# A change to a kernel

A Trainium2 kernel in raw Bass. Each change is traced through the code before it is run; then its result is given, and at the end why.

## The inputs

From the reference program:

~~~python
kernel_name = 'mk_recurrent_d1_jaxref_r8_5aaa19'
_drawn_inputs = setup_inputs
def setup_inputs(seed: int=0):
    np.random.seed(seed)
    _w = jnp.asarray
    def _L0_attn_setup():
        import jax, jax.numpy as jnp
        import numpy as np
        KEY_DIM = 128
        SCALE = KEY_DIM ** (-0.5)
        key = jax.random.key(seed)
        k1, k2, k3, k4 = jax.random.split(key, 4)
        B, S, E = (4, 256, 128)
        x = jax.random.normal(k1, (B, S, E), dtype=jnp.float32)
        WQ = jax.random.normal(k2, (KEY_DIM, E), dtype=jnp.float32) * E ** (-0.5)
        WK = jax.random.normal(k3, (KEY_DIM, E), dtype=jnp.float32) * E ** (-0.5)
        WV = jax.random.normal(k4, (KEY_DIM, E), dtype=jnp.float32) * E ** (-0.5)
        return {'x': x, 'WQ': WQ, 'WK': WK, 'WV': WV}
    _L0_attn_in = _L0_attn_setup()
    def _L0_ffn_setup():
        import jax, jax.numpy as jnp
        import numpy as np
        EPS = 1e-06
        N_EXPERTS = 8
        def _rms_norm(x, scale, eps=EPS):
            mean_sq = jnp.mean(x.astype(jnp.float32) ** 2, axis=-1, keepdims=True)
            s = scale.astype(jnp.float32) * jax.lax.rsqrt(mean_sq + eps)
            return x * s.astype(x.dtype)
        def _dist2(x, y):
            nx = jnp.sum(x ** 2, axis=-1)[..., :, None]
            ny = jnp.sum(y ** 2, axis=-1)[..., None, :]
            return nx + ny - 2.0 * (x @ y.T)
        key = jax.random.key(seed)
        ks = jax.random.split(key, 5)
        dim, hidden, E = (128, 256, N_EXPERTS)
        x = jax.random.normal(ks[0], (4, 256, dim), dtype=jnp.float32)
        scale = jnp.ones((dim,), dtype=jnp.float32)
        centroids = jax.random.normal(ks[1], (E, dim), dtype=jnp.float32)
        up_w = jax.random.normal(ks[2], (E, dim, hidden * 2), dtype=jnp.float32) * dim ** (-0.5)
        down_w = jax.random.normal(ks[3], (E, hidden, dim), dtype=jnp.float32) * hidden ** (-0.5)
        return {'x': x, 'scale': scale, 'centroids': centroids, 'up_w': up_w, 'down_w': down_w}
    _L0_ffn_in = _L0_ffn_setup()
    _d = {'L0_attn_x': _L0_attn_in['x'], 'L0_attn_WQ': _L0_attn_in['WQ'], 'L0_attn_WK': _L0_attn_in['WK'], 'L0_attn_WV': _L0_attn_in['WV'], 'L0_ffn_scale': _L0_ffn_in['scale'], 'L0_ffn_centroids': _L0_ffn_in['centroids'], 'L0_ffn_up_w': _L0_ffn_in['up_w'], 'L0_ffn_down_w': _L0_ffn_in['down_w']}
    _x0 = _d['L0_attn_x']
    _d['L0_attn_x'] = jax.random.normal(jax.random.fold_in(jax.random.key(seed), 1), (4, 512, 128), dtype=_x0.dtype)
    del _x0
    return _d
def setup_inputs(seed=0):
    import zlib
    import numpy as np
    out = dict(_drawn_inputs(seed))
    spreads = {'L0_ffn_scale': (1.0, 0.2)}
    factors = {}
    for name, (base, spread) in spreads.items():
        noise = np.random.default_rng([zlib.crc32(name.encode()), seed]).standard_normal(out[name].shape)
        drawn = base * np.exp(spread * noise) if base else spread * noise
        out[name] = jnp.asarray(drawn.astype(out[name].dtype))
    for name, factor in factors.items():
        out[name] = (out[name] * factor).astype(out[name].dtype)
    return out
~~~

## The kernel

This version passes the check below. Parts that the changes do not touch are left out, as marked.

~~~python
import concourse.bass as bass
from concourse import mybir
from contextlib import ExitStack
F32 = mybir.dt.float32
BF16 = mybir.dt.bfloat16
I32 = mybir.dt.int32
ALU = mybir.AluOpType
ACT = mybir.ActivationFunctionType
AX = mybir.AxisListType
P = 128
MASKED = -1e30
MAX_FLOOR = -1e29
LN_EPS = 1e-5
RMS_EPS = 1e-6
def build(nc, x_in, wq_in, wk_in, wv_in, scale_in, cent_in, up_in, down_in, out, xf_dram, gate_dram):
    B, S, D = x_in.shape
    E = cent_in.shape[0]
    H = down_in.shape[1]
    H2 = 2 * H
    T = B * S
    NT = T // P
    TB = S // P
    HC = H // P
    PAIRS = NT + E - 1
    PAIR_COLS = -(-PAIRS // 4) * 4
    LAG = E - 1
    SCALE = float(D) ** -0.5
# ... lines 28 to 34 left out
    with ExitStack() as ctx:
        def sb(name, shape, dt=F32):
            return ctx.enter_context(nc.sbuf_tensor(name, shape, dt))
        def sem(name):
            return ctx.enter_context(nc.semaphore(name))
        bank = [ctx.enter_context(nc.psum_tensor(f"bank{n}", [P, 512], F32)) for n in range(8)]
        x = sb("x", [P, NT, D])
        wq, wk, wv = sb("wq", [P, D]), sb("wk", [P, D]), sb("wv", [P, D])
        cent = sb("cent", [E, D])
        scale = sb("scale", [P, 1])
# ... lines 45 to 50 stand in the diff
        ones_bf = sb("ones_bf", [P, P], BF16)
        ones = sb("ones", [P, P])
        lane_no = sb("lane_no", [P, P, NT], BF16)
# ... lines 54 to 57 left out
        pair_no = sb("pair_no", [P, PAIR_COLS, E])
        pair_expert = sb("pair_expert", [P, PAIR_COLS, E])
# ... lines 60 to 62 left out
        st = {n: sb("st_" + n, [P, NT]) for n in
              ("sum", "dif", "m2", "mean", "dsq", "ssq", "var", "inv", "rms2")}
        rad = sb("rad", [P, 2, NT])
# ... lines 66 to 71 stand in the diff
        wvT = sb("wvT", [P, D])
        zT = sb("zT", [P, T])
        pen = sb("pen", [P, 2, S])
        prob = sb("prob", [P, 3, S])
        row_max = sb("row_max", [P, NT])
        neg_max = sb("neg_max", [P, NT])
        row_sum = sb("row_sum", [P, NT])
        row_inv = sb("row_inv", [P, NT])
        probT = sb("probT", [P, 2, TB, S])
        mixT = sb("mixT", [P, 2, S])
# ... lines 82 to 89 stand in the diff
        onehot = sb("onehot", [P, E, NT], BF16)
        run = sb("run", [P, E + 1])
        run_i = sb("run_i", [P, 2, E], I32)
        run_tiles, used, pairs_of, pairs_end = (sb(n, [P, E]) for n in ("run_tiles", "used", "pairs_of", "pairs_end"))
        pairs_start = sb("pairs_start", [P, E])
        place = sb("place", [P, NT], I32)
        place_lane, place_tile = sb("place_lane", [P, NT], I32), sb("place_tile", [P, NT], I32)
# ... lines 97 to 102 left out
        ended = sb("ended", [P, PAIR_COLS, E])
        expert_f = sb("expert_f", [P, PAIR_COLS])
        chosen = sb("chosen", [P, PAIR_COLS, E])
        chosen_run = sb("chosen_run", [P, PAIR_COLS, 3, E])
        pair_run = sb("pair_run", [P, PAIR_COLS, 3])
        tile_f = sb("tile_f", [P, PAIR_COLS])
# ... lines 109 to 118 left out
        mixed = sb("mixed", [P, NT, D])
        gate = sb("gate", [P, NT, D])
        gate_tok = sb("gate_tok", [P, NT, D])
# ... lines 122 to 127 stand in the diff
        stat_step, rad_ready, root_ready, stats_ready = (
            sem(n) for n in ("stat_step", "rad_ready", "root_ready", "stats_ready"))
        xn_ready, xf_ready = sem("xn_ready"), sem("xf_ready")
        xf_stored = [sem(f"xf_stored{b}") for b in range(B)]
# ... lines 132 to 138 stand in the diff
            sem(n) for n in ("score_psum", "pen_ready", "masked_ready", "max_ready", "prob_ready"))
        probT_psum, probT_ready = sem("probT_psum"), sem("probT_ready")
        mixT_psum, mixT_ready = sem("mixT_psum"), sem("mixT_ready")
        attn_psum, attn_ready, row_inv_ready = sem("attn_psum"), sem("attn_ready"), sem("row_inv_ready")
        route_step, onehot_ready, rank_psum = sem("route_step"), sem("onehot_ready"), sem("rank_psum")
        hot_ready, order_psum, order_ready, pairs_ready = (
            sem(n) for n in ("hot_ready", "order_psum", "order_ready", "pairs_ready"))
        gathered = [sem(f"gathered{t}") for t in range(NT)]
        scattered = sem("scattered")
        mixed_begun = sem("mixed_begun")
        rowsT_psum, rowsT_ready, up_cur_ready, up_psum, silu_ready, hidT_ready = (
            sem(n) for n in ("rowsT_psum", "rowsT_ready", "up_cur_ready", "up_psum", "silu_ready", "hidT_ready"))
        down_psum, mixed_ready, gate_ready = sem("down_psum"), sem("mixed_ready"), sem("gate_ready")
        gates_loaded = [sem(f"gates_loaded{b}") for b in range(B)]
        prod_ready, fin_ready, stored = sem("prod_ready"), sem("fin_ready"), sem("stored")
        xnT_bank = bank[0:4]
        zT_bank = [bank[4], bank[5], bank[6], bank[4]]
        route_bank = bank[7]
        dist_ps = route_bank[:, 0:NT * 16].rearrange("p (i c) -> p i c", c=16)
        norm_ps = route_bank[:, 256:256 + E]
        rank_ps = route_bank[:, 0:E * NT]
        count_ps = route_bank[:, E * NT:2 * E * NT]
        order_ps = route_bank[:, 256:256 + 2 * NT]
        score_bank = bank[0:3]
        probT_bank = bank[3:5]
        mixT_bank, attn_bank = bank[5], bank[6]
# ... lines 165 to 175 stand in the diff
            return 0 <= p < PAIRS
        def load_numbers(eng, table, name, c, per_pair, most):
            regs = [eng.alloc_register(f"{name}{c * CHUNK + i // per_pair}_{i % per_pair}")
# ... lines 179 to 185 left out
        def _(sp):
            for b in range(B):
                sp.dma_start(x[:, b * TB:(b + 1) * TB, :], x_tiles[:, b * TB:(b + 1) * TB, :]
                             ).then_inc(x_loaded[b], 16)
            sp.dma_start(wq[:, :], wq_in).then_inc(qk_loaded, 16)
            sp.dma_start(wk[:, :], wk_in).then_inc(qk_loaded, 16)
# ... lines 192 to 197 stand in the diff
                         down_in.rearrange("e (c p) d -> p e c d", p=P)).then_inc(down_loaded, 16)
            for b in range(B):
                sp.wait_ge(xf_ready, (b + 1) * (TB + 1))
                sp.dma_start(xf_tiles[:, b * TB:(b + 1) * TB, :], xf[:, b * TB:(b + 1) * TB, :]
                             ).then_inc(xf_stored[b], 16)
            sp.wait_ge(scattered, 16 * NT)
            for b in range(B):
                sp.dma_start(gate_tok[:, b * TB:(b + 1) * TB, :], gate_tiles[:, b * TB:(b + 1) * TB, :]
                             ).then_inc(gates_loaded[b], 16)
            for b in range(B):
                sp.wait_ge(fin_ready, b + 1)
                sp.dma_start(out_tiles[:, b * TB:(b + 1) * TB, :], fin[:, b * TB:(b + 1) * TB, :]
                             ).then_inc(stored, 16)
            sp.wait_ge(stored, 16 * B)
        @block.gpsimd
        def _(pool):
# ... lines 214 to 222 left out
            g.affine_select(out=ident_bf[:, :], in_=ident_bf[:, :], compare_op=ALU.not_equal, fill=1.0,
                            base=0, pattern=[[-1, P]], channel_multiplier=1).then_inc(ident_made, 1)
# ... lines 225 to 231 left out
            g.memset(run[:, 0:1], 0.0).then_inc(consts_made, 1)
            def count(dst, pattern, base, lanes):
                g.iota(dst, pattern=pattern, base=base, channel_multiplier=lanes,
# ... lines 235 to 238 left out
            count(token_no[:, :, 0:1], [[P, NT]], 0, 0)
            count(token_no[:, :, 1:2], [[0, NT]], 0, 1)
# ... lines 241 to 249 stand in the diff
                              root[:, 1, b * TB:(b + 1) * TB].unsqueeze(2)).then_inc(xf_ready, 1)
            for b in range(B):
# ... lines 252 to 269 left out
        def _(act):
# ... lines 271 to 273 left out
            def copy_z(b):
                act.wait_ge(zT_psum, b + 1)
                a.activation(zT[:, b * S:(b + 1) * S], zT_bank[b][:, :], ACT.Copy).then_inc(zT_ready[b], 1)
            def copy_probT(n):
                b, q = divmod(n, TB)
                act.wait_ge(probT_psum, n + 1)
                if q == 0 and b >= 2:
                    act.wait_ge(mixT_psum, b - 1)
                a.activation(probT[:, b % 2, 0:q + 1, q * P:(q + 1) * P],
                                     probT_bank[n % 2][:, 0:width(q)].rearrange("p (j c) -> p j c", c=P),
                                     ACT.Copy).then_inc(probT_ready, 1)
            def copy_mix(b):
                act.wait_ge(mixT_psum, b + 1)
                if b >= 2:
                    act.wait_ge(attn_psum, b - 1)
                a.activation(mixT[:, b % 2, :], mixT_bank[:, :], ACT.Copy).then_inc(mixT_ready, 1)
# ... lines 290 to 294 left out
            load_table(ACT.Exp)
            act.wait_ge(weights_psum, 3)
            act.wait_ge(small_loaded, 32)
            a.activation(centT_scaled[:, :], bank[6][:, 0:E], ACT.Identity, bias=0.0,
                         scale=scale[:, 0:1]).then_inc(weights_ready, 1)
            a.activation(centT_sq[:, :], bank[6][:, 0:E], ACT.Square).then_inc(weights_ready, 1)
            a.activation(qk[:, :], bank[4][:, 0:D], ACT.Copy).then_inc(weights_ready, 1)
            a.activation(wvT[:, :], bank[5][:, 0:D], ACT.Copy).then_inc(weights_ready, 1)
# ... lines 303 to 328 stand in the diff
                    c = (n + TB) // TB
                    act.wait_ge(rowsT_psum, c + 1)
                    a.activation(rowsT[:, c * TB:(c + 1) * TB, :], rowsT_bank[c % 2][:, :].rearrange("p (i c) -> p i c", c=P),
                                 ACT.Identity, bias=0.0, scale=scale[:, 0:1]).then_inc(rowsT_ready, 1)
                t = n
                if exists(t):
                    act.wait_ge(up_psum, t + 1)
                    if t >= 2:
                        act.wait_ge(hidT_ready, t - 1)
                    a.activation(silu_g[:, t % 2, :, :], up_bank[t % 2][:, H:H2].rearrange("p (c i) -> p c i", c=HC),
                                 ACT.Silu).then_inc(silu_ready, 1)
                t = n - GATE_LAG
# ... lines 341 to 360 stand in the diff
                    last = v.bn_stats(bn[:, i, :], x[:, i, :])
                if b == B - 1:
                    link(last)
            def statistics():
                s_ = {n: t[:, :] for n, t in st.items()}
                mean_e, m2_e, mean_o, m2_o = (bn[:, :, c] for c in (1, 2, 4, 5))
                v.tensor_tensor(s_["sum"], mean_e, mean_o, ALU.add)
                v.tensor_tensor(s_["m2"], m2_e, m2_o, ALU.add)
                link(v.tensor_tensor(s_["dif"], mean_e, mean_o, ALU.subtract))
                link(v.tensor_tensor(s_["dsq"], s_["dif"], s_["dif"], ALU.mult))
                link(v.scalar_tensor_tensor(out=s_["ssq"], in0=s_["dsq"], scalar=D / 4, in1=s_["m2"],
# ... lines 372 to 376 left out
                v.tensor_scalar(rad[:, 1, :], s_["dif"], RMS_EPS, None, ALU.add).then_inc(rad_ready, 1)
                link(v.tensor_scalar(s_["mean"], s_["sum"], 0.5, None, ALU.mult))
            def normalise():
                dve.wait_ge(root_ready, 1)
                link(v.reciprocal(rroot[:, :, :], root[:, :, :]))
                v.tensor_tensor(st["rms2"][:, :], rroot[:, 1, :], rroot[:, 1, :], ALU.mult).then_inc(stats_ready, 1)
                for i in range(NT):
                    v.tensor_scalar(xn[:, i, :], x[:, i, :], st["mean"][:, i:i + 1], rroot[:, 0, i:i + 1],
                                    ALU.subtract, ALU.mult).then_inc(xn_ready, 1)
            for b in range(B):
                moments(b)
            statistics()
            normalise()
            def over_tiles(ap):
# ... lines 391 to 408 stand in the diff
                                ).then_inc(onehot_ready, 1)
            def place_tokens():
# ... lines 411 to 426 stand in the diff
                                lane_no[:, :, :], ALU.is_equal).then_inc(hot_ready, 1)
                link(v.tensor_tensor(hot_tile[:, :, :], place_tile[:, :].unsqueeze(2).broadcast_to([P, NT, NT]),
                                     tile_no[:, :, :], ALU.is_equal))
                v.tensor_tensor(hot_val[:, :, :, :], hot_tile[:, :, :].unsqueeze(2).broadcast_to([P, NT, 2, NT]),
                                token_no[:, :, :].unsqueeze(3).broadcast_to([P, NT, 2, NT]), ALU.mult
                                ).then_inc(hot_ready, 1)
            def read_order():
                dve.wait_ge(order_psum, 1)
# ... lines 435 to 488 stand in the diff
            def finish_attention(b):
                tiles = slice(b * TB, (b + 1) * TB)
                dve.wait_ge(prob_ready, (b + 1) * TB)
                v.reciprocal(row_inv[:, tiles], row_sum[:, tiles]).then_inc(row_inv_ready, 1)
                dve.wait_ge(row_inv_ready, b + 1)
                dve.wait_ge(attn_psum, b + 1)
# ... lines 495 to 515 stand in the diff
                if exists(t):
                    if t % CHUNK == 0:
                        numbers = load_numbers(dve, pair_numbers, "number", t // CHUNK, 3,
                                               [NT - 1, (E - 1) * H2, (E - 1) * H])
                        tiles.extend(numbers[0::3])
# ... lines 521 to 527 left out
                if exists(t):
# ... lines 529 to 531 left out
                    v.tensor_tensor(hidT[:, t % 3, :, :], up_bank[t % 2][:, 0:H].rearrange("p (c i) -> p c i", c=HC),
                                    silu_g[:, t % 2, :, :], ALU.mult).then_inc(hidT_ready, 1)
                t = n - 2
                if exists(t):
                    dve.wait_ge(down_psum, t + 1)
                    dve.wait_ge(mixed_begun, min(t, NT - 1) + 1)
                    if t >= 1:
                        dve.wait_ge(mixed_ready, t)
# ... lines 540 to 555 stand in the diff
            def keep_busy(turns):
                with pe.Fori(0, turns) as _:
# ... lines 558 to 564 left out
            m.matmul(bank[4][:, 0:D], wq[:, :], wk[:, :], start=True, stop=True).then_inc(weights_psum, 1)
            pe.wait_ge(v_loaded, 16)
            m.transpose(bank[5][:, 0:D], wv[:, :], ident[:, :]).then_inc(weights_psum, 1)
            keep_busy(4)
            def transpose_tokens(b):
                for i in range(TB):
                    pe.wait_ge(xn_ready, b * TB + i + 1)
                    last = m.transpose(xnT_bank[b][:, i * P:(i + 1) * P], xn[:, b * TB + i, :], ident[:, :])
                last.then_inc(xnT_psum, 1)
            def project_queries(b):
                pe.wait_ge(xnT_ready, b + 1)
                if b == 0:
                    pe.wait_ge(weights_ready, 4)
                if b == 3:
                    pe.wait_ge(zT_ready[0], 1)
                m.matmul(zT_bank[b][:, :], qk[:, :], xnT[:, b * S:(b + 1) * S], start=True, stop=True
                         ).then_inc(zT_psum, 1)
            def distances(b):
                pe.wait_ge(xnT_ready, b + 1)
# ... lines 584 to 608 stand in the diff
                m.matmul(rank_ps, not_before[:, :], hot, start=True, stop=True)
                m.matmul(count_ps, ones_bf[:, :], hot, start=True, stop=True).then_inc(rank_psum, 1)
            def invert_order():
                pe.wait_ge(hot_ready, 2)
                for i in range(NT):
                    last = m.matmul(order_ps, hot_lane[:, :, i], hot_val[:, i, :, :].rearrange("p c a -> p (c a)"),
                                    start=(i == 0), stop=(i == NT - 1))
                last.then_inc(order_psum, 1)
            def scores(n):
                b, q = divmod(n, TB)
                w = width(q)
                if n >= 3:
                    pe.wait_ge(masked_ready, n - 2)
                if q == 0:
                    pe.wait_ge(zT_ready[b], 1)
                m.matmul(score_bank[n % 3][:, 0:w], zT[:, n * P:(n + 1) * P], xnT[:, b * S:b * S + w],
                         start=True, stop=False)
                m.matmul(score_bank[n % 3][:, w - P:w], ident_bf[:, :], causal[:, :], start=False, stop=True
                         ).then_inc(score_psum, 1)
            def transpose_prob(n):
                pe.wait_ge(prob_ready, n + 1)
                if n >= 2:
                    pe.wait_ge(probT_ready, n - 1)
                for j in range(n % TB + 1):
                    last = m.transpose(probT_bank[n % 2][:, j * P:(j + 1) * P], prob[:, n % 3, j * P:(j + 1) * P],
                                       ident[:, :])
                last.then_inc(probT_psum, 1)
            def mix_tokens(b):
                pe.wait_ge(probT_ready, (b + 1) * TB)
                if b >= 1:
                    pe.wait_ge(mixT_ready, b)
                for j in range(TB):
                    last = m.matmul(mixT_bank[:, j * P:S], xn[:, b * TB + j, :], probT[:, b % 2, j, j * P:S],
                                    start=(j == 0), stop=(j == TB - 1))
                last.then_inc(mixT_psum, 1)
            def project_values(b):
                pe.wait_ge(mixT_ready, b + 1)
                if b >= 1:
                    pe.wait_ge(attn_ready, b)
                for i in range(TB):
# ... lines 649 to 671 stand in the diff
                    c = (n + TB) // TB
                    if c >= 2:
                        pe.wait_ge(rowsT_ready, c - 1)
                    for i in range(TB):
                        pe.wait_ge(gathered[c * TB + i], 16)
                        last = m.transpose(rowsT_bank[c % 2][:, i * P:(i + 1) * P], rows[:, c * TB + i, 0:D], ident[:, :])
                    last.then_inc(rowsT_psum, 1)
                t = n
                if exists(t):
                    pe.wait_ge(rowsT_ready, min(t, NT - 1) // TB + 1)
                    pe.wait_ge(up_cur_ready, t + 1)
                    if t >= 2:
                        pe.wait_ge(hidT_ready, t - 1)
                    for c in range(H2 // P):
# ... lines 686 to 691 stand in the diff
                    tiles.extend(numbers[0::3])
                    down_starts.extend(numbers[2::3])
# ... lines 694 to 700 stand in the diff
                                        down[:, bass.ds(down_starts[t] + c * D, D)], start=(c == 0), stop=(c == HC - 1))
# ... lines 702 to 709 stand in the diff
    import numpy as _np
    import concourse.bacc as _bacc
# ... lines 712 to 726 left out
~~~

## The check

Each version is built for the chip and then run in the instruction-level simulator with its race detector on. The run must end, and the outputs must be finite and agree with the reference within bounds. A version can fail by a data race, a semaphore race, a deadlock, NaN or inf, wrong values, a read of memory that it has not written, or a refusal by the build. The simulator fills memory that was never written with NaN and refuses most reads of bytes that still belong to an earlier tile.

## Change 1, to the kernel above

~~~diff
--- before.py
+++ after.py
@@ -45,6 +45,7 @@
         up = sb("up", [P, E * H2])
         down = sb("down", [P, E * HC * D])
         ident = sb("ident", [P, P])
+        scale_row = sb("scale_row", [P, D])
         ident_bf = sb("ident_bf", [P, P], BF16)
         causal = sb("causal", [P, P], BF16)
         not_before = sb("not_before", [P, P], BF16)
@@ -66,6 +67,7 @@
         root = sb("root", [P, 2, NT])
         rroot = sb("rroot", [P, 2, NT])
         xn = sb("xn", [P, NT, D])
+        xs = sb("xs", [P, NT, D])
         xf = sb("xf", [P, NT, ROW])
         xnT = sb("xnT", [P, T])
         qk = sb("qk", [P, D])
@@ -82,8 +84,8 @@
         attn = sb("attn", [P, NT, D])
         centT_scaled = sb("centT_scaled", [P, E])
         centT_sq = sb("centT_sq", [P, E])
-        sqT = sb("sqT", [P, T])
-        nx = sb("nx", [P, NT])
+        xs_sq = sb("xs_sq", [P, 4, D])
+        xs_norm, nx = sb("xs_norm", [P, NT]), sb("nx", [P, NT])
         rt = {n: sb("rt_" + n, [P, E, NT]) for n in
               ("dot", "norms", "dist", "eq", "eqw", "cum", "base", "full", "pick")}
         dmin, amin = sb("dmin", [P, NT]), sb("amin", [P, NT])
@@ -122,6 +124,7 @@
         fin = sb("fin", [P, NT, D])
         x_loaded = [sem(f"x_loaded{b}") for b in range(B)]
         qk_loaded, v_loaded, small_loaded = sem("qk_loaded"), sem("v_loaded"), sem("small_loaded")
+        scale_row_loaded = sem("scale_row_loaded")
         up_loaded, down_loaded = sem("up_loaded"), sem("down_loaded")
         tables_loaded = sem("tables_loaded")
         zeroed, ident_made, consts_made = sem("zeroed"), sem("ident_made"), sem("consts_made")
@@ -132,7 +135,7 @@
         weights_psum, weights_ready = sem("weights_psum"), sem("weights_ready")
         norms_psum = sem("norms_psum")
         xnT_psum, xnT_ready = sem("xnT_psum"), sem("xnT_ready")
-        sqT_ready = sem("sqT_ready")
+        xs_ready, xs_norm_ready, xs_norm_ready_2 = sem("xs_ready"), sem("xs_norm_ready"), sem("xs_norm_ready_2")
         zT_psum, zT_ready = sem("zT_psum"), [sem(f"zT_ready{b}") for b in range(B)]
         dist_psum = sem("dist_psum")
         score_psum, pen_ready, masked_ready, max_ready, prob_ready = (
@@ -165,11 +168,14 @@
         up_bank = bank[0:2]
         rowsT_bank = [bank[7], bank[2]]
         down_bank = bank[3:5]
-        EARLY = 3 * TB
+        EARLY = 2 * TB
         def width(q):
             return (q + 1) * P
         GATE_LAG = LAG + 3
         STEPS = range(-4, NT + GATE_LAG)
+        DRAIN = {-4: EARLY, -3: EARLY + 1, 0: EARLY + 2, 2: EARLY + 3}
+        assert EARLY % 3 == 2
+        RESUME = {PAIRS - 1: EARLY, PAIRS: EARLY + 1}
         CHUNK = 4
         assert PAIRS <= PAIR_COLS and PAIR_COLS % CHUNK == 0 and CHUNK == TB
         def exists(p):
@@ -192,6 +198,8 @@
             sp.dma_start(cent[:, :], cent_in).then_inc(small_loaded, 16)
             sp.dma_start(scale[:, :], scale_in.rearrange("(p a) -> p a", a=1)).then_inc(small_loaded, 16)
             sp.dma_start(wv[:, :], wv_in).then_inc(v_loaded, 16)
+            sp.dma_start(scale_row[:, :], scale_in.rearrange("(a d) -> a d", a=1).broadcast_to([P, D])
+                         ).then_inc(scale_row_loaded, 16)
             sp.dma_start(up[:, :].rearrange("p (e n) -> p e n", e=E), up_in.rearrange("e d h -> d e h")
                          ).then_inc(up_loaded, 16)
             sp.dma_start(down[:, :].rearrange("p (e c n) -> p e c n", e=E, c=HC),
@@ -241,9 +249,15 @@
             count(pair_no[:, :, :], [[1, PAIR_COLS], [0, E]], 0, 0)
             count(pair_expert[:, :, :], [[0, PAIR_COLS], [1, E]], 0, 0)
             count(lane_col[:, :], [[0, 1]], 0, 1)
+            pool.wait_ge(scale_row_loaded, 16)
+            for b in range(B):
+                tiles = slice(b * TB, (b + 1) * TB)
+                pool.wait_ge(xn_ready, (b + 1) * TB)
+                g.tensor_tensor(xs[:, tiles, :], xn[:, tiles, :],
+                                scale_row[:, :].unsqueeze(1).broadcast_to([P, TB, D]), ALU.mult
+                                ).then_inc(xs_ready, 1)
             for b in range(B):
                 for i in range(b * TB, (b + 1) * TB):
-                    pool.wait_ge(xn_ready, i + 1)
                     g.tensor_scalar(xf[:, i, 0:D], xn[:, i, :], rroot[:, 1, i:i + 1], 1.0, ALU.mult, ALU.mult
                                     ).then_inc(xf_ready, 1)
                 g.tensor_copy(xf[:, b * TB:(b + 1) * TB, D:ROW],
@@ -303,26 +317,35 @@
             def copy_xT(b):
                 act.wait_ge(xnT_psum, b + 1)
                 a.activation(xnT[:, b * S:(b + 1) * S], xnT_bank[b][:, :], ACT.Copy).then_inc(xnT_ready, 1)
-            def square_xT(b):
-                a.activation(sqT[:, b * S:(b + 1) * S], xnT_bank[b][:, :], ACT.Square, scale=scale[:, 0:1]
-                             ).then_inc(sqT_ready, 1)
-            for b in range(B):
-                copy_xT(b)
-                square_xT(b)
+            def norms(b):
+                act.wait_ge(xs_ready, b + 1)
+                for i in range(b * TB, (b + 1) * TB):
+                    if i >= 2:
+                        act.wait_ge(xs_norm_ready, i - 1)
+                    a.activation(xs_sq[:, i % 2, :], xs[:, i, :], ACT.Square, accum_out=xs_norm[:, i:i + 1]
+                                 ).then_inc(xs_norm_ready, 1)
+            copy_xT(0)
+            copy_xT(1)
+            norms(0)
+            copy_xT(2)
+            norms(1)
+            copy_xT(3)
+            copy_z(0)
             copy_z(1)
+            copy_z(2)
             copy_z(3)
-            def exps(first, end):
-                for n in range(first, end + 3):
-                    if first <= n - 2 < end:
-                        copy_probT(n - 2)
-                    if n < end:
-                        w = width(n % TB)
-                        act.wait_ge(max_ready, n + 1)
-                        a.activation(prob[:, n % 3, 0:w], prob[:, n % 3, 0:w], ACT.Exp, bias=neg_max[:, n:n + 1],
-                                     scale=SCALE, accum_out=row_sum[:, n:n + 1]).then_inc(prob_ready, 1)
-                    if n - 3 >= first and (n - 3) % TB == TB - 1:
-                        copy_mix((n - 3) // TB)
-            exps(0, EARLY)
+            def attend(n, first, end):
+                if first <= n - 2 < end:
+                    copy_probT(n - 2)
+                if n < end:
+                    w = width(n % TB)
+                    act.wait_ge(max_ready, n + 1)
+                    a.activation(prob[:, n % 3, 0:w], prob[:, n % 3, 0:w], ACT.Exp, bias=neg_max[:, n:n + 1],
+                                 scale=SCALE, accum_out=row_sum[:, n:n + 1]).then_inc(prob_ready, 1)
+                if n - 3 >= first and (n - 3) % TB == TB - 1:
+                    copy_mix((n - 3) // TB)
+            for n in range(EARLY):
+                attend(n, 0, EARLY)
             act.wait_ge(tables_loaded, 2)
             def step(n):
                 if n % TB == 0 and 0 <= n + TB < NT:
@@ -341,20 +364,26 @@
                 if 0 <= t < NT:
                     act.wait_ge(mixed_ready, t + LAG + 1)
                     a.activation(gate[:, t, :], mixed[:, t, :], ACT.Silu).then_inc(gate_ready, 1)
+                if n in DRAIN:
+                    attend(DRAIN[n], 0, EARLY)
             load_table(ACT.Silu)
             for n in STEPS:
                 step(n)
             act.wait_ge(tables_loaded, 3)
             load_table(ACT.Exp)
-            exps(EARLY, NT)
+            for n in range(EARLY, NT + 4):
+                attend(n, EARLY, NT)
         @block.vector
         def _(dve):
             v = nc.vector
             steps = [0]
-            def link(ins):
+            def link(ins, meanwhile=None):
                 steps[0] += 1
+                done = steps[0]
                 ins.then_inc(stat_step, 1)
-                dve.wait_ge(stat_step, steps[0])
+                if meanwhile:
+                    meanwhile()
+                dve.wait_ge(stat_step, done)
             def moments(b):
                 dve.wait_ge(x_loaded[b], 16)
                 for i in range(b * TB, (b + 1) * TB):
@@ -391,18 +420,29 @@
                 return ap.unsqueeze(2).broadcast_to([P, E, NT])
             def over_experts(ap):
                 return ap.unsqueeze(1).broadcast_to([P, E, NT])
+            def norms(b):
+                dve.wait_ge(xs_ready, b + 1)
+                for i in range(b * TB, (b + 1) * TB):
+                    if i >= 2 * TB + 2:
+                        dve.wait_ge(xs_norm_ready_2, i - 2 * TB - 1)
+                    v.tensor_tensor_reduce(xs_sq[:, 2 + i % 2, :], xs[:, i, :], xs[:, i, :], 1.0, 0.0, ALU.mult, ALU.add,
+                                           xs_norm[:, i:i + 1]).then_inc(xs_norm_ready_2, 1)
             def choose_experts():
                 dve.wait_ge(consts_made, 13)
                 dve.wait_ge(stats_ready, 1)
+                dve.wait_ge(xs_norm_ready, 2 * TB)
+                dve.wait_ge(xs_norm_ready_2, 2 * TB)
+                link(v.tensor_tensor(nx[:, :], xs_norm[:, :], st["rms2"][:, :], ALU.mult))
                 dve.wait_ge(dist_psum, 1)
-                link(v.tensor_tensor(nx[:, :], dist_ps[:, :, E], st["rms2"][:, :], ALU.mult))
                 link(v.tensor_tensor(rt["norms"][:, :, :], over_experts(nx[:, :]), over_tiles(norm_ps), ALU.add))
                 link(v.scalar_tensor_tensor(out=rt["dot"][:, :, :],
                                             in0=dist_ps[:, :, 0:E].rearrange("p i e -> p e i"), scalar=-2.0,
                                             in1=over_experts(rroot[:, 1, :]), op0=ALU.mult, op1=ALU.mult))
                 link(v.tensor_tensor(rt["dist"][:, :, :], rt["norms"][:, :, :], rt["dot"][:, :, :], ALU.add))
-                link(v.tensor_reduce(dmin[:, :], rt["dist"][:, :, :].rearrange("p e i -> p i e"), AX.X, ALU.min))
-                link(v.tensor_tensor(rt["eq"][:, :, :], rt["dist"][:, :, :], over_experts(dmin[:, :]), ALU.is_equal))
+                link(v.tensor_reduce(dmin[:, :], rt["dist"][:, :, :].rearrange("p e i -> p i e"), AX.X, ALU.min),
+                     lambda: mask_zeros(0))
+                link(v.tensor_tensor(rt["eq"][:, :, :], rt["dist"][:, :, :], over_experts(dmin[:, :]), ALU.is_equal),
+                     lambda: find_max(0))
                 link(v.tensor_tensor(rt["eqw"][:, :, :], rt["eq"][:, :, :], expert_no[:, :, :], ALU.mult))
                 link(v.tensor_reduce(amin[:, :], rt["eqw"][:, :, :].rearrange("p e i -> p i e"), AX.X, ALU.min))
                 v.tensor_tensor(onehot[:, :, :], expert_no[:, :, :], over_experts(amin[:, :]), ALU.is_equal
@@ -411,16 +451,19 @@
                 flat = "p e i -> p (e i)"
                 dve.wait_ge(rank_psum, 1)
                 link(v.tensor_tensor_scan(rt["cum"][:, :, :].rearrange(flat), carry_on[:, :, :].rearrange(flat),
-                                          count_ps, 0.0, ALU.mult, ALU.add))
+                                          count_ps, 0.0, ALU.mult, ALU.add), lambda: negate_max(1))
                 link(v.tensor_tensor_scan(run[:, 1:E + 1], ones[:, 0:E], rt["cum"][:, :, NT - 1], 0.0,
                                           ALU.mult, ALU.add))
-                link(v.tensor_tensor(rt["base"][:, :, :], over_tiles(run[:, 0:E]), rt["cum"][:, :, :], ALU.add))
+                link(v.tensor_tensor(rt["base"][:, :, :], over_tiles(run[:, 0:E]), rt["cum"][:, :, :], ALU.add),
+                     lambda: mask_zeros(2))
                 link(v.tensor_tensor(rt["full"][:, :, :].rearrange(flat), rt["base"][:, :, :].rearrange(flat),
                                      rank_ps, ALU.add))
-                link(v.tensor_tensor(rt["pick"][:, :, :], rt["full"][:, :, :], onehot[:, :, :], ALU.mult))
+                link(v.tensor_tensor(rt["pick"][:, :, :], rt["full"][:, :, :], onehot[:, :, :], ALU.mult),
+                     lambda: find_max(2))
                 with nc.allow_low_precision(reason="places are whole numbers below 2^24"):
                     link(v.tensor_reduce(place[:, :], rt["pick"][:, :, :].rearrange("p e i -> p i e"), AX.X, ALU.add))
-                link(v.tensor_scalar(place_lane[:, :], place[:, :], P - 1, None, ALU.bitwise_and))
+                link(v.tensor_scalar(place_lane[:, :], place[:, :], P - 1, None, ALU.bitwise_and),
+                     lambda: negate_max(2))
                 v.tensor_scalar(place_tile[:, :], place[:, :], 7, None, ALU.logical_shift_right)
                 link(v.tensor_copy(place_lane_bf[:, :], place_lane[:, :]))
                 v.tensor_tensor(hot_lane[:, :, :], place_lane_bf[:, :].unsqueeze(1).broadcast_to([P, P, NT]),
@@ -435,54 +478,61 @@
                 with nc.allow_low_precision(reason="tokens are whole numbers below 2^24"):
                     v.tensor_reduce(token_of[:, :], order_ps.rearrange("p (c a) -> p a c", c=2), AX.X, ALU.add
                                     ).then_inc(order_ready, 1)
-            def list_pairs():
+            def list_pairs(n):
                 start, end = run[:, 0:E], run[:, 1:E + 1]
                 v.tensor_copy(run_i[:, 0, :], start)
                 v.tensor_copy(run_of[:, 0, :], start)
                 v.tensor_copy(run_of[:, 1, :], end)
                 v.tensor_tensor(used[:, :], end, start, ALU.is_gt)
-                link(v.tensor_scalar(run_i[:, 1, :], end, float(P - 1), None, ALU.add))
-                link(v.tensor_scalar(run_i[:, :, :], run_i[:, :, :], 7, None, ALU.logical_shift_right))
-                link(v.tensor_tensor(run_tiles[:, :], run_i[:, 1, :], run_i[:, 0, :], ALU.subtract))
+                link(v.tensor_scalar(run_i[:, 1, :], end, float(P - 1), None, ALU.add), lambda: mask_zeros(n))
+                link(v.tensor_scalar(run_i[:, :, :], run_i[:, :, :], 7, None, ALU.logical_shift_right),
+                     lambda: negate_max(n - 1))
+                link(v.tensor_tensor(run_tiles[:, :], run_i[:, 1, :], run_i[:, 0, :], ALU.subtract), lambda: find_max(n))
                 link(v.tensor_tensor(pairs_of[:, :], run_tiles[:, :], used[:, :], ALU.mult))
                 link(v.tensor_tensor_scan(pairs_end[:, :], ones[:, 0:E], pairs_of[:, :], 0.0, ALU.mult, ALU.add))
                 link(v.tensor_tensor(pairs_start[:, :], pairs_end[:, :], pairs_of[:, :], ALU.subtract))
                 v.tensor_tensor(run_of[:, 2, :], run_i[:, 0, :], pairs_start[:, :], ALU.subtract)
-            def list_pairs_2():
+            def list_pairs_2(n):
                 shape = [P, PAIR_COLS, E]
                 link(v.tensor_tensor(ended[:, :, :], pairs_end[:, :].unsqueeze(1).broadcast_to(shape),
-                                     pair_no[:, :, :], ALU.is_le))
-                link(v.tensor_reduce(expert_f[:, :], ended[:, :, :], AX.X, ALU.add))
+                                     pair_no[:, :, :], ALU.is_le), lambda: mask_zeros(n))
+                link(v.tensor_reduce(expert_f[:, :], ended[:, :, :], AX.X, ALU.add), lambda: negate_max(n - 1))
                 v.tensor_scalar(expert_c[:, :], expert_f[:, :], float(E - 1), None, ALU.min)
                 link(v.tensor_tensor(chosen[:, :, :], expert_f[:, :].unsqueeze(2).broadcast_to(shape),
-                                     pair_expert[:, :, :], ALU.is_equal))
+                                     pair_expert[:, :, :], ALU.is_equal), lambda: find_max(n))
                 link(v.tensor_tensor(chosen_run[:, :, :, :], chosen[:, :, :].unsqueeze(2).broadcast_to([P, PAIR_COLS, 3, E]),
                                      run_of[:, :, :].unsqueeze(1).broadcast_to([P, PAIR_COLS, 3, E]), ALU.mult))
                 link(v.tensor_reduce(pair_run[:, :, :], chosen_run[:, :, :, :], AX.X, ALU.add))
-            def list_pairs_3():
-                link(v.tensor_tensor(tile_f[:, :], pair_run[:, :, 2], pair_no[:, :, 0], ALU.add))
-                link(v.tensor_scalar(tile_f[:, :], tile_f[:, :], float(NT - 1), None, ALU.min))
+            def list_pairs_3(n):
+                link(v.tensor_tensor(tile_f[:, :], pair_run[:, :, 2], pair_no[:, :, 0], ALU.add), lambda: mask_zeros(n))
+                link(v.tensor_scalar(tile_f[:, :], tile_f[:, :], float(NT - 1), None, ALU.min), lambda: negate_max(n - 1))
                 numbers = pair_numbers[:, :].rearrange("p (n k) -> p n k", k=3)
                 v.tensor_copy(numbers[:, :, 0], tile_f[:, :])
                 v.tensor_scalar(numbers[:, :, 1], expert_c[:, :], float(H2), None, ALU.mult)
                 v.tensor_scalar(numbers[:, :, 2], expert_c[:, :], float(H), None, ALU.mult)
                 link(v.scalar_tensor_tensor(out=bounds[:, :, :], in0=tile_f[:, :].unsqueeze(2).broadcast_to([P, PAIR_COLS, 2]),
-                                            scalar=-float(P), in1=pair_run[:, :, 0:2], op0=ALU.mult, op1=ALU.add))
+                                            scalar=-float(P), in1=pair_run[:, :, 0:2], op0=ALU.mult, op1=ALU.add),
+                     lambda: find_max(n))
                 link(v.tensor_scalar(above[:, :], bounds[:, :, 0], lane_col[:, 0:1], None, ALU.is_le))
                 link(v.scalar_tensor_tensor(out=pair_mask[:, :], in0=bounds[:, :, 1], scalar=lane_col[:, 0:1],
                                             in1=above[:, :], op0=ALU.is_gt, op1=ALU.mult))
                 v.engine_nop().then_inc(pairs_ready, 1)
-            def mask_scores(n):
+            def mask_zeros(n):
                 w = width(n % TB)
                 dve.wait_ge(score_psum, n + 1)
+                if n >= 2:
+                    dve.wait_ge(masked_ready, n - 1)
                 v.tensor_scalar(pen[:, n % 2, 0:w], score_bank[n % 3][:, 0:w], 0.0, MASKED,
                                 ALU.is_equal, ALU.mult).then_inc(pen_ready, 1)
+            def find_max(n):
+                w = width(n % TB)
                 dve.wait_ge(pen_ready, n + 1)
                 if n >= 3:
                     dve.wait_ge(probT_psum, n - 2)
                 v.tensor_tensor_reduce(prob[:, n % 3, 0:w], score_bank[n % 3][:, 0:w], pen[:, n % 2, 0:w],
                                        1.0, MASKED, ALU.add, ALU.max, row_max[:, n:n + 1]
                                        ).then_inc(masked_ready, 1)
+            def negate_max(n):
                 dve.wait_ge(masked_ready, n + 1)
                 v.tensor_scalar(neg_max[:, n:n + 1], row_max[:, n:n + 1], MAX_FLOOR, -SCALE,
                                 ALU.max, ALU.mult).then_inc(max_ready, 1)
@@ -495,21 +545,33 @@
                 v.tensor_tensor(attn[:, tiles, :], attn_bank[:, :].rearrange("p (i d) -> p i d", d=D),
                                 row_inv[:, tiles].unsqueeze(2).broadcast_to([P, TB, D]), ALU.mult
                                 ).then_inc(attn_ready, 1)
-            def attend(first, end, between={}):
-                for n in range(first, end + 4):
-                    for part in between.get(n, ()):
-                        part()
-                    if n < end:
-                        mask_scores(n)
-                    if n - 4 >= first and (n - 4) % TB == TB - 1:
-                        finish_attention((n - 4) // TB)
-            def copy_z(b):
-                dve.wait_ge(zT_psum, b + 1)
-                v.tensor_copy(zT[:, b * S:(b + 1) * S], zT_bank[b][:, :]).then_inc(zT_ready[b], 1)
-            copy_z(0)
-            copy_z(2)
+            def attend(n, first, end):
+                if n < end:
+                    mask_zeros(n)
+                if first < n <= end:
+                    negate_max(n - 1)
+                if n < end:
+                    find_max(n)
+                if n - 4 >= first and (n - 4) % TB == TB - 1:
+                    finish_attention((n - 4) // TB)
+            norms(2)
+            norms(3)
             choose_experts()
-            attend(0, EARLY, {2: [place_tokens], 4: [read_order], 7: [list_pairs], 8: [list_pairs_2], 9: [list_pairs_3]})
+            negate_max(0)
+            mask_zeros(1)
+            find_max(1)
+            place_tokens()
+            mask_zeros(3)
+            find_max(3)
+            read_order()
+            negate_max(3)
+            attend(4, 4, EARLY)
+            list_pairs(5)
+            list_pairs_2(6)
+            list_pairs_3(7)
+            finish_attention(0)
+            for n in range(TB * 2, EARLY):
+                attend(n, 0, EARLY)
             up_starts, tiles = [], []
             def step(n):
                 t = n + 2
@@ -540,16 +602,25 @@
                     v.scalar_tensor_tensor(out=tile_at(mixed, tiles[t]), in0=down_bank[t % 2][:, 0:D],
                                            scalar=pair_mask[:, t:t + 1], in1=tile_at(mixed, tiles[t]),
                                            op0=ALU.mult, op1=ALU.add).then_inc(mixed_ready, 1)
+                if n in DRAIN:
+                    attend(DRAIN[n], 0, EARLY)
+                if n - 1 in RESUME:
+                    attend(RESUME[n - 1], EARLY, NT)
             for n in STEPS:
                 step(n)
-            attend(EARLY, NT)
-            for b in range(B):
+            for n in range(EARLY + 2, NT + 3):
+                attend(n, EARLY, NT)
+            def finish(b):
                 tiles = slice(b * TB, (b + 1) * TB)
                 dve.wait_ge(gates_loaded[b], 16)
                 v.tensor_tensor(fin[:, tiles, :], attn[:, tiles, :], gate_tok[:, tiles, :], ALU.mult
                                 ).then_inc(prod_ready, 1)
                 dve.wait_ge(prod_ready, b + 1)
                 v.tensor_tensor(fin[:, tiles, :], fin[:, tiles, :], x[:, tiles, :], ALU.add).then_inc(fin_ready, 1)
+            for b in range(B - 1):
+                finish(b)
+            finish_attention(B - 1)
+            finish(B - 1)
         @block.tensor
         def _(pe):
             m = nc.tensor
@@ -584,25 +655,20 @@
                 if b == 0:
                     pe.wait_ge(weights_ready, 4)
                 for i in range(b * TB, (b + 1) * TB):
-                    m.matmul(dist_ps[:, i, 0:E], xnT[:, i * P:(i + 1) * P], centT_scaled[:, :], start=True, stop=True)
-                pe.wait_ge(sqT_ready, b + 1)
-                for i in range(b * TB, (b + 1) * TB):
-                    last = m.matmul(dist_ps[:, i, E:E + 1], sqT[:, i * P:(i + 1) * P], ones[:, 0:1], start=True, stop=True)
+                    last = m.matmul(dist_ps[:, i, 0:E], xnT[:, i * P:(i + 1) * P], centT_scaled[:, :], start=True, stop=True)
                 if b == B - 1:
                     last.then_inc(dist_psum, 1)
             transpose_tokens(0)
             transpose_tokens(1)
-            project_queries(0)
             distances(0)
             m.matmul(norm_ps, ones[:, :], centT_sq[:, :], start=True, stop=True)
+            project_queries(0)
             transpose_tokens(2)
             distances(1)
+            project_queries(1)
             transpose_tokens(3)
-            project_queries(1)
             distances(2)
             distances(3)
-            project_queries(2)
-            project_queries(3)
             def rank_tokens():
                 pe.wait_ge(onehot_ready, 1)
                 hot = onehot[:, :, :].rearrange("p e i -> p (e i)")
@@ -649,23 +715,37 @@
                     last = m.matmul(attn_bank[:, i * D:(i + 1) * D], mixT[:, b % 2, i * P:(i + 1) * P], wvT[:, :],
                                     start=True, stop=True)
                 last.then_inc(attn_psum, 1)
-            def attend(first, end, between={}):
-                for n in range(first, end + 4):
-                    for part in between.get(n, ()):
-                        part()
-                    if n < end:
-                        scores(n)
-                    if first <= n - 2 < end:
-                        transpose_prob(n - 2)
-                    if n - 3 >= first and (n - 3) % TB == TB - 1:
-                        mix_tokens((n - 3) // TB)
-                    if n - 4 >= first and (n - 4) % TB == TB - 1:
-                        project_values((n - 4) // TB)
+            def attend(n, first, end):
+                if n < end:
+                    if n == first > 0:
+                        pe.wait_ge(rowsT_ready, NT // TB)
+                    if n == first + 1 > 1:
+                        pe.wait_ge(hidT_ready, PAIRS)
+                    scores(n)
+                if first <= n - 2 < end:
+                    if n - 2 == first > 0:
+                        pe.wait_ge(mixed_ready, PAIRS)
+                    transpose_prob(n - 2)
+                if n - 3 >= first and (n - 3) % TB == TB - 1:
+                    mix_tokens((n - 3) // TB)
+                if n - 4 >= first and (n - 4) % TB == TB - 1:
+                    project_values((n - 4) // TB)
             pe.wait_ge(consts_made, 2)
-            attend(0, EARLY, {2: [rank_tokens], 5: [invert_order]})
+            scores(0)
+            scores(1)
+            pe.wait_ge(xnT_ready, B)
+            scores(2)
+            rank_tokens()
+            project_queries(2)
+            project_queries(3)
+            transpose_prob(0)
+            attend(3, 0, EARLY)
+            invert_order()
+            for n in range(4, EARLY):
+                attend(n, 0, EARLY)
             pe.wait_ge(pairs_ready, 1)
             pe.wait_ge(down_loaded, 16)
-            pe.wait_ge(probT_ready, EARLY)
+            pe.wait_ge(masked_ready, EARLY)
             tiles, down_starts = [], []
             def step(n):
                 if n % TB == 0 and 0 <= n + TB < NT:
@@ -686,6 +766,10 @@
                         last = m.matmul(up_bank[t % 2][:, c * P:(c + 1) * P], up_cur[:, t % 3, c * P:(c + 1) * P],
                                         tile_at(rowsT, tiles[t]), start=True, stop=True)
                     last.then_inc(up_psum, 1)
+                if n in DRAIN:
+                    attend(DRAIN[n], 0, EARLY)
+                if n in RESUME:
+                    attend(RESUME[n], EARLY, NT)
                 t = n + 2
                 if exists(t) and t % CHUNK == 0:
                     numbers = load_numbers(pe, pair_numbers, "number", t // CHUNK, 3, [NT - 1, (E - 1) * H2, (E - 1) * H])
@@ -694,7 +778,9 @@
                 t = n - 2
                 if exists(t):
                     pe.wait_ge(hidT_ready, t + 1)
-                    if t >= 2:
+                    if t < 2:
+                        pe.wait_ge(probT_ready, EARLY)
+                    else:
                         pe.wait_ge(mixed_ready, t - 1)
                     for c in range(HC):
                         last = m.matmul(down_bank[t % 2][:, 0:D], hidT[:, t % 3, c, :],
@@ -702,8 +788,8 @@
                     last.then_inc(down_psum, 1)
             for n in STEPS:
                 step(n)
-            pe.wait_ge(mixed_ready, PAIRS)
-            attend(EARLY, NT)
+            for n in range(EARLY + 2, NT + 4):
+                attend(n, EARLY, NT)
 _INS = ["L0_attn_x", "L0_attn_WQ", "L0_attn_WK", "L0_attn_WV",
         "L0_ffn_scale", "L0_ffn_centroids", "L0_ffn_up_w", "L0_ffn_down_w"]
 def kernel(**inputs):
~~~

### Trace

**Step 1. Hunks in order.**
- Buffers: adds `scale_row` [128,128], `xs` [128,16,128], `xs_sq` [128,4,128], `xs_norm`; drops `sqT`.
- Semaphores: adds `scale_row_loaded`, `xs_ready`, `xs_norm_ready`, `xs_norm_ready_2`; drops `sqT_ready`.
- Constants: `EARLY` 12→8; `DRAIN`, `RESUME` tables.
- SP: one broadcast load. Pool: four `xs` products ahead of the `xf` loop.
- ACT: `norms(0..1)`, all four `copy_z`, per-index `attend`.
- DVE: `link` takes `meanwhile`; `norms(2..3)`; `mask_scores` split in three and woven into routing; `finish` reordered at the tail.
- PE: column E of `dist_ps` dropped; query projections moved; `attend` per index, with new waits.

Numbers: NT=16, TB=4, E=8, PAIRS=23, STEPS -4..25, DRAIN {-4:8,-3:9,0:10,2:11}, RESUME {22:8,23:9}.

**Step 2. Norms.** Is every new buffer written before it is read? `scale_row` is loaded with +16 and Pool waits 16. `xs` for b follows `xn_ready >= 4(b+1)`; those increments follow the linked `rroot`, so dropping the per-tile wait before `xf` loses nothing. ACT uses `xs_sq` slots 0,1; at i=2 it waits `xs_norm_ready` 1, at i=7 it waits 6. DVE uses slots 2,3; at i=10 it waits `xs_norm_ready_2` 1, at i=15 it waits 6. Each semaphore ends at 8, and `choose_experts` waits 8 and 8. The value is the sum of (scale·xn)², as the removed matmul gave. Column E is read nowhere now. GpSimd's operands are all SBUF. SBUF growth is about 2.6 KiB per partition.

**Step 3. Front-end deadlock question.** ACT's `copy_z(2)` needs `zT_psum` 3, and PE's `project_queries(2)` sits behind `rank_tokens`, hence behind `onehot_ready`. DVE reaches onehot through `mask_zeros(0)`, needing `score_psum` 1. PE's `scores(0)` needs only `zT_ready[0]`, which ACT gives with `copy_z(0)` before blocking. ACT's norms precede that. No cycle. `negate_max(0)` then lets exp 0 run, giving `prob_ready` 1 for `transpose_prob(0)`.

**Step 4. Middle trips, n=3..7.** PE `scores(3)` waits `masked_ready` 1; `transpose_prob(1)` waits `prob_ready` 2, fed by `negate_max(1)` inside `place_tokens`. `invert_order` then gets `hot_ready` 2. DVE `find_max(3)` needs `probT_psum` 1, already issued on PE. `list_pairs(5)` needs `score_psum` 6; PE's n=4 needs `prob_ready` 3 from `negate_max(2)`, done. `list_pairs_3(7)` needs `score_psum` 8; PE's n=6 `mix_tokens(0)` needs `probT_ready` 4, from ACT `attend(5)`. `finish_attention(0)` needs `attn_psum` 1, via `copy_mix(0)` in ACT `attend(6)`, after `negate_max(6)`. The chain advances, and `pairs_ready` precedes that wait.

**Step 5. Slots and `meanwhile`.** `pen` has two slots: `mask_zeros(n)` waits `masked_ready >= n-1`, so `find_max(n-2)` is finished. `find_max` waits `pen_ready`, and `negate_max` waits `masked_ready`. `link` saves `done` before `meanwhile` and waits on it afterwards; no lambda calls `link`. The self-waits hold.

**Step 6. Drain.** `negate_max(7)` runs in DVE step -4, and ACT exp 7 precedes ACT's steps, so `prob_ready` 8 is met for `transpose_prob(7)` at PE step -3. Step 0 gives `mix_tokens(1)` and `copy_mix(1)`. Step 2 gives `project_values(1)` before PE's down matmul, and DVE's `finish_attention(1)` after its mixed update. No crossing. Only Copy runs on ACT here after the Silu load, while exp 7 ran before it.

**Step 7. PSUM banks.** `rowsT_bank[1]` is bank 2 and `up_bank` is 0,1, all freed by `masked_ready` 8. Down banks 3,4 wait `probT_ready` 8 for t=0,1. `scores(8)` uses bank 2 after `rowsT_ready` 4; `scores(9)` uses bank 0 after `hidT_ready` 23; `transpose_prob(8)` uses bank 3 after `mixed_ready` 23. Early on, `transpose_prob(1)` writes bank 4 after `prob_ready` 2, and ACT's exps queue behind `copy_z(3)`. ACT is strict FIFO, so that read is over.

**Step 8. Resume deadlock question.** PE step 23 waits `hidT_ready` 23 before issuing down for t=21. Does DVE need that down first? The printed DVE order puts hidT ahead of the t=n-2 update, whose wait is `down_psum` 22 in step 23. The line fixing hidT's t is left out; with t=n or n-1, hidT(22) precedes that wait, and no cycle shows.

**Step 9. DVE tail.** The loop is `range(EARLY + 2, NT + 3)` = 10..18. `finish_attention(2)` comes at n=15; n=19 is gone and its work is called by hand:
`for b in range(B - 1): finish(b)`, `finish_attention(B - 1)`, `finish(B - 1)`.
`finish_attention(3)` ends with a `v.tensor_tensor` writing `attn[:, 12:16, :]`, `.then_inc(attn_ready, 1)`. The next DVE work is `finish(3)`: `dve.wait_ge(gates_loaded[b], 16)`, then a `v.tensor_tensor` reading `attn[:, 12:16, :]`.

Does anything order that read after the write? `gates_loaded[3]` counts a DMA that SP issues after `scattered`; neither depends on `attn`. DVE never waits `attn_ready`; only PE does, up to 3. `prod_ready >= 4` comes after the read. `row_inv_ready` 4 and `attn_psum` 4 come before the write.

In the old order, three `finish` calls stood between, and `prod_ready >= 1` made DVE wait for an instruction issued after the batch-3 write, so that write was finished. The reorder removes this cover. For b=0..2 later self-waits still lie between: `finish_attention(2)` at n=15 is followed by `finish(0)`, which waits on `prod_ready`.

**Step 10. Does same-engine order close it?** The Trainium skill's VectorE page says the DRAIN does not make a same-engine read-after-write safe without a semaphore: a following op sees the writer's last columns stale. Both instructions start at partition 0; the first reads PSUM and SBUF, the second two SBUF tensors. No semaphore wait concerns the write. The kernel guards such pairs elsewhere, as with `dve.wait_ge(prod_ready, b + 1)`. The pair is unordered on every schedule.

**Step 11. Weighing.** The norms, woven routing, drain, resume and bank handovers close on printed waits. The one open access is the `attn` read in `finish(B - 1)` directly behind its write in `finish_attention(B - 1)`. The forecast is a data race on `attn` for batch 3, reported by the detector near the end of the run. The residual doubt is whether the detector counts pairs on one engine.

Verdict before the run: it fails with a data race (chance of passing: 8 in 100).

### Result

The version failed with a data race.

~~~text
RaceCondition: Single-core race (core 0)
READ(attn) without proper synchronization with prior op WRITE(attn) which is DVE instruction #256, but this READ is only synchronized with DVE instructions through #255.
Prior Instruction I-1285 : DVE TensorTensor wait:S[attn_psum]>=4 out=[dt.float32@attn_set+1536:[[2048, 128], [1, 512]]] in=[dt.float32@bank6_set:[[512, 128], [1, 512]], dt.float32@row_inv_set+12:[[16, 128], [1, 4], [0, 128]]] op=AluOpType.mult  update:S[attn_ready]++1
Current Instruction I-1287 : DVE TensorTensor wait:S[gates_loaded3]>=16 out=[dt.float32@fin_set+1536:[[2048, 128], [1, 512]]] in=[dt.float32@attn_set+1536:[[2048, 128], [1, 512]], dt.float32@gate_tok_set+1536:[[2048, 128], [1, 512]]] op=AluOpType.mult  update:S[prod_ready]++1
~~~

## Trying a fix

Step 9 found this fault. The write is `finish_attention(3)`, with `attn_psum` 4, offset 1536 = 12 * 128 and `attn_ready` as its update; the read is `finish(3)`, which waits only for `gates_loaded3` 16. The repair makes DVE wait for `attn_ready` 4 before that read.

~~~diff
--- before.py
+++ after.py
@@ -621,4 +621,5 @@
                 finish(b)
             finish_attention(B - 1)
+            dve.wait_ge(attn_ready, B)
             finish(B - 1)
         @block.tensor
~~~

`attn_ready` gets one increment per batch, four in all, and the new wait counts every one, so no uncounted increment can race with it. All four are issued earlier on DVE, and the last needs only `attn_psum` 4, so no cycle arises. Batches 0 to 2 keep their cover from waits on `prod_ready`. The remaining risk is a hidden fault after the reported read, where only the final add and the store remain, or wrong values. Chance of passing: 92 in 100.

The patched version passed the check.

The run confirms that the wait cures the fault, and it gives up none of the change; the patched version was not run on a chip. Two forecast claims are false. "needs only `attn_psum` 4": that write also stands behind `prob_ready` 16 and `row_inv_ready` 4. "Batches 0 to 2 keep their cover from waits on `prod_ready`": batch 0 is read before any such wait, and earlier ones such as `masked_ready` 16 cover it.

## Why change 1 failed

By the VectorE page and the race message, DVE queue order does not make a read-after-write safe. Before the change, the `prod_ready` wait in `finish(0)`, on a product issued after the write, protected the read. Whether a chip is harmed is unclear and not run: the page measured stale values for a scalar operand and a copy of a just-written tail, whereas this read starts at the first of 512 columns.

The trace in hindsight. The forecast before the first run was right. Step 9 decided it: no wait on `attn_ready`, and the `prod_ready` cover lost.

Step 3 is false in "PE's `scores(0)` needs only `zT_ready[0]`": `pe.wait_ge(consts_made, 2)` stands before it on PE. This is harmless, as the patched version runs to the end.

Step 10 is false in "sees the writer's last columns stale" for any "following op": the page measured a `tensor_copy` of the tail, about 32 bf16 columns.

Step 8 rested on the left-out line that sets the hidT index; the patched version keeps that order and ends, so the simulator shows no deadlock there. Step 11's doubt about pairs on one engine is settled for this VectorE pair: the detector reports it.

To carry over. When a change reorders work on VectorE, find for each read of bytes written by an earlier VectorE instruction the wait that covered it, and check that this wait still stands between the two. It may be a wait on another instruction issued after the write.
